# A change to a kernel

A Trainium2 kernel in raw Bass. Each change is traced through the code before it is run; then its result is given, and at the end why.

## The inputs

From the reference program:

~~~python
kernel_name = 'mk_recurrent_d2_jaxref_r8_bc4d9f'
~~~

The reference program's inputs, by name, type and shape:

~~~text
L0_attn_x: float32 [16, 256, 128]
L0_attn_gamma: float32 [128]
L0_attn_w_q: float32 [128, 1024]
L0_attn_w_kv: float32 [128, 2048]
L0_attn_null_kv: float32 [16, 4, 64]
L0_attn_q_scale: float32 [64]
L0_attn_k_scale: float32 [64]
L0_attn_w_out: float32 [1024, 128]
L0_ffn_gate_W: float32 [128, 8]
L0_ffn_gate_b: float32 [8]
L0_ffn_W1: float32 [8, 128, 512]
L0_ffn_b1: float32 [8, 512]
L0_ffn_W2: float32 [8, 512, 128]
L0_ffn_b2: float32 [8, 128]
L1_attn_Wq: float32 [128, 128]
L1_attn_Wk: float32 [128, 128]
L1_attn_Wv: float32 [128, 128]
L1_attn_Wfc: float32 [128, 128]
L1_attn_bfc: float32 [128]
L1_attn_gamma: float32 [128]
L1_attn_beta: float32 [128]
L1_ffn_Wg: float32 [128, 8]
L1_ffn_W1: float32 [8, 128, 512]
L1_ffn_b1: float32 [8, 512]
L1_ffn_W2: float32 [8, 512, 128]
L1_ffn_b2: float32 [8, 128]
~~~

## The kernel

This version passes the check below. Parts that the changes do not touch are left out, as marked.

~~~python
import concourse.bass as bass
from concourse import mybir
from contextlib import ExitStack
F32, I32 = mybir.dt.float32, mybir.dt.int32
ACT, ALU, AX = mybir.ActivationFunctionType, mybir.AluOpType, mybir.AxisListType
NB, N, D = 16, 256, 128
P = 128
T = NB * N
NT = T // P
H, DH = 16, 64
HC = H // 2
NNULL = 2
# ... lines 13 to 48 left out
def block_kernel(nc, a):
# ... lines 50 to 54 left out
    with ctx:
# ... lines 56 to 59 left out
        bank = [ctx.enter_context(nc.psum_tensor(f"bank{i}", [P, 512], F32)) for i in range(8)]
        RING, SBANK, OBANK, MISC, TRB = bank[0:2], bank[2:4], bank[4:6], bank[6], bank[7]
# ... lines 62 to 66 left out
        XN = sb("XN", [P, NT, D])
# ... lines 68 to 75 left out
        MV = small[:, 176:240].rearrange("p (n s) -> p n s", s=2)
        VE, RSTD, T1, T2 = (small[:, 240 + 32 * i:272 + 32 * i] for i in range(4))
        G1W, G2W = small[:, 368:400], small[:, 400:432]
        ST6 = small[:, 432:624].rearrange("p (n s) -> p n s", s=6)
        gw1, gw0 = small[:, 624:632], small[:, 632:640]
# ... lines 81 to 105 left out
        OnT = take(H * DH).rearrange("p (c n) -> p c n", c=HC)
        xa = take(2 * N).rearrange("p (i n) -> p i n", i=2)
        ss = take(64).rearrange("p (t n) -> p t n", t=2)
        rn = take(64).rearrange("p (t n) -> p t n", t=2)
        nw1, nw2, c15 = take(64), take(64), take(64)
        xh = take(64).rearrange("p (t n) -> p t n", t=2)
        nkT = take(2 * H)
        snr = take(64)
        nsn = take(64)
        nmn = take(32)
        nm = take(32)
        den = take(32)
        ntmp = take(64)
        pn = take(64)
        pns = take(64)
        rden = take(32)
        pnT = take(P, 2 * H)
        nkp = take(P, 2 * H)
        attn_end = at[0]
        XN2 = qT[:, :, :, :].rearrange("p i c n -> p (i c n)").rearrange("p (t n) -> p t n", t=NT)
        XNT = kT[:, :, :, :].rearrange("p i c n -> p (i c n)")
        zeros = PTb[:, 0, :]
        at[0] = 0
        wb = take(NBUF * WCOLS).rearrange("p (i n) -> p i n", i=NBUF)
        b2b = take(NBUF * D).rearrange("p (i n) -> p i n", i=NBUF)
        xb = take(NBUF * 2 * D).rearrange("p (i t n) -> p i t n", i=NBUF, t=2)
        xbT = take(2 * BLK).rearrange("p (i n) -> p i n", i=2)
        hT = take(2 * FC * BLK).rearrange("p (i n) -> p i n", i=2)
        yb = take(2 * 2 * D).rearrange("p (i n) -> p i n", i=2)
        assert at[0] <= ffn_room
        GA = take(2 * NT * D).rearrange("p (k t n) -> p k t n", k=2, t=NT)
        XN1T = take(NT * D)
        AO = take(NT * D).rearrange("p (t n) -> p t n", t=NT)
        wq1, wk1, wv1, wfc = (take(D) for _ in range(4))
        xa1 = take(2 * N).rearrange("p (i n) -> p i n", i=2)
        qk1 = take(2 * 2 * N).rearrange("p (i n) -> p i n", i=2)
        v1 = take(3 * N).rearrange("p (i n) -> p i n", i=3)
        s1b = take(2 * 384).rearrange("p (i n) -> p i n", i=2)
        p1b = take(2 * 384).rearrange("p (i n) -> p i n", i=2)
        pt1 = take(384)
        nm1, den1, rd1 = (take(4) for _ in range(3))
        LG, EQ, M1, M2, R1, R2 = (take(256) for _ in range(6))
        TOT, INC = take(512), take(512)
        MX, KM, MX2, PZ, KEPT1, KEPT2 = (take(32) for _ in range(6))
        CNT = take(64)
        CMP = take(320)
        route_end = at[0]
# ... lines 153 to 159 stand in the diff
            "pt_evac", "pnT_full", "pnT_evac", "o_full", "on_done", "y_full", "y_evac",
            *[f"rows_in{q}" for q in range(NBUF)], *[f"w_in{q}" for q in range(NBUF)], "xT_full", "xT_evac", "h_full", "gelu_done",
            "ye_full", "ye_evac", "stored0", "stored1", *[f"gathered{q}" for q in range(8)], "silu_done", "gated", "x_back", "x1_ready",
            "l1w_in", "qkv1_full", "qk1_evac", "v1_evac", "s1_full", "ttr1_done", "exp1_done", "pt1_full",
            "pt1_evac", "o1_full", "rd1_done", "o1_done", "xa1_in0", "xa1_in1", "ao_ready", "ao_T", "ao_evac",
            "fc_full", "attn1_done", "gate_exp", "out_ready", "out_done", "wexp")}
        class Chain:
            def __init__(self, eng, s):
                self.eng, self.s, self.n = eng, s, 0
            def __call__(self, ins):
                ins.then_inc(self.s, 1)
                self.n += 1
                self.eng.wait_ge(self.s, self.n)
        def ring_use(b, use, more=2):
            if isinstance(b, int) and b == -1:
                return RING_FIRST.index(use)
            base = b * RING_STEP + RING_START
            if more == 0:
                base = RING_START + (NB - 2) * RING_STEP + len(ring_order(1))
            return base + ring_order(more).index(use)
        def ring_bank(use, more=2, start=False):
            if start:
                return RING_FIRST.index(use) % 2
            return ring_use(0, use, more) % 2
        def pairs(eng, first, last, body):
            n = (last - first + 1) // 2
            if n > 0:
                with eng.Fori(0, n) as i:
                    body(i * 2 + first, first % 2)
                    body(i * 2 + (first + 1), (first + 1) % 2)
            if (last - first + 1) % 2:
                body(last, last % 2)
        def rsqrt(eng, link, out, x, t1, t2, seed=True):
            if seed:
                link(eng.tensor_scalar(t1.bitcast(I32), x.bitcast(I32), 1, None, ALU.logical_shift_right))
                link(eng.tensor_scalar(out.bitcast(I32), t1.bitcast(I32), -1.0, RSQRT_MAGIC, ALU.mult, ALU.add))
            for _ in range(3):
                link(eng.tensor_tensor(t1, out, out, ALU.mult))
                link(eng.tensor_tensor(t2, t1, x, ALU.mult))
                link(eng.tensor_scalar(t1, t2, -0.5, 1.5, ALU.mult, ALU.add))
                link(eng.tensor_tensor(out, out, t1, ALU.mult))
        NMR = VE
        def norm_stats(v, link, src, i0, n):
            for i in range(i0, i0 + n):
                ins = v.bn_stats(ST6[:, i], src[:, i])
            link(ins)
            for i in range(i0, i0 + n):
                ins = v.bn_aggr(MV[:, i], ST6[:, i])
            link(ins)
            s = slice(i0, i0 + n)
            link(v.tensor_scalar(VE[:, s], MV[:, s, 1], EPS, None, ALU.add))
            rsqrt(v, link, RSTD[:, s], VE[:, s], T1[:, s], T2[:, s])
            v.scalar_tensor_tensor(out=NMR[:, s], in0=MV[:, s, 0], scalar=-1.0, in1=RSTD[:, s], op0=ALU.mult,
                                   op1=ALU.mult).then_inc(S["stats_ready"], 1)
        def normalise_tiles(act, src, dst, i0, n, stats, done):
            act.wait_ge(S["stats_ready"], stats)
            for i in range(i0, i0 + n):
                act.activation(dst[:, i], src[:, i], ACT.Identity, bias=NMR[:, i:i + 1], scale=RSTD[:, i:i + 1])\
                   .then_inc(done, 1)
# ... lines 219 to 221 left out
        def masks(v, link, layer, mem, M1, M2):
# ... lines 223 to 225 left out
            def first_max(M, lg, mx):
                link(v.tensor_reduce(mx, te(lg), AX.X, ALU.max))
                link(v.tensor_tensor(te(EQ), te(lg), up(mx), ALU.is_equal))
                link(v.tensor_tensor(te(EQ), te(EQ), w8, ALU.mult))
                link(v.tensor_reduce(KM, te(EQ), AX.X, ALU.max))
                v.tensor_tensor(te(M), te(EQ), up(KM), ALU.is_equal).then_inc(S["mask_ready"], 1)
            first_max(M1, LG, MX)
            if layer:
                v.wait_ge(S["mask_ready"], 2)
                link(v.scalar_tensor_tensor(out=R2, in0=M1, scalar=3.0 * NEG, in1=LG, op0=ALU.mult, op1=ALU.add))
                first_max(M2, R2, MX2)
        def totals(v, link, layer, mem, keep=None):
            TOT = mem[4]
            v.wait_ge(S["rank_full"], layer + 1)
            if keep is not None:
                v.tensor_copy(keep, SBANK[0][:, 0:256])
            for k in range(1 + layer):
                ins = v.tensor_copy(et(TOT[:, 256 * k:256 * k + 256]),
                                    te(SBANK[1][:, 256 * k:256 * k + 256]).rearrange("p t e -> p e t"))
            ins.then_inc(S["rank_evac"], 1)
            v.wait_ge(S["rank_evac"], layer + 1)
        def counts(v, link, layer, mem):
            LG, EQ, R1, R2, TOT, INC, MX, KM, MX2, PZ, CNT, CMP = mem
            for k in range(1 + layer):
                tot, inc = TOT[:, 256 * k:256 * k + 256], INC[:, 256 * k:256 * k + 256]
                link(v.tensor_tensor_scan(inc, cc(C_RS, 256), tot, 0.0, ALU.mult, ALU.add))
                link(v.tensor_copy(CNT[:, 8 * k:8 * k + 8], et(inc)[:, :, NT - 1]))
                link(v.tensor_tensor(inc, inc, tot, ALU.subtract))
# ... lines 254 to 258 left out
        def blocks(v, link, layer, mem):
# ... lines 260 to 266 left out
            link(v.tensor_tensor_scan(bend, ones[:, 0:E], nblk, 0.0, ALU.mult, ALU.add))
            link(v.tensor_tensor(bst, bend, nblk, ALU.subtract))
            link(v.tensor_scalar(bst, bst, float(BLK), None, ALU.mult))
# ... lines 270 to 279 left out
        def rows(v, link, layer, mem, M1, M2, before):
            LG, EQ, R1, R2, TOT, INC, MX, KM, MX2, PZ, CNT, CMP = mem
            for k in range(1 + layer):
# ... lines 283 to 286 left out
                link(v.tensor_tensor(EQ, R1, M, ALU.mult))
                link(v.tensor_reduce(PZ, te(EQ), AX.X, ALU.add))
                link(v.tensor_tensor(te(EQ), te(M), CNT[:, 40:48].unsqueeze(1).to_broadcast([P, NT, E]), ALU.mult))
                link(v.tensor_reduce(KM, te(EQ), AX.X, ALU.add))
                link(v.tensor_tensor(KM, KM, PZ, ALU.add))
                if layer:
                    kept = (KEPT1, KEPT2)[k]
                    link(v.tensor_scalar(kept, PZ, float(CAP), None, ALU.is_lt))
                    link(v.tensor_scalar(MX2, kept, -BIG, BIG, ALU.mult, ALU.add))
                    link(v.tensor_tensor(KM, KM, MX2, ALU.add))
                v.tensor_copy(slots[:, k, :], KM).then_inc(S["slots_ready"], 1)
        def gates(v, link, mem, M1, M2):
# ... lines 299 to 301 left out
            v.tensor_tensor(te(R2), te(LG), up(MX), ALU.subtract).then_inc(S["gate_exp"], 1)
# ... lines 303 to 305 left out
            link(v.tensor_tensor(te(R1), te(R1), up(KM), ALU.mult))
            for W, M in ((G1W, M1), (G2W, M2)):
                link(v.tensor_tensor(EQ, R1, M, ALU.mult))
# ... lines 309 to 311 left out
            for W, kept in ((G1W, KEPT1), (G2W, KEPT2)):
                link(v.tensor_tensor(W, W, KM, ALU.mult))
                link(v.tensor_tensor(W, W, kept, ALU.mult))
        def scatter_rows(pool, layer, tiles=range(NT)):
            for k in range(1 + layer):
                pool.wait_ge(S["slots_ready"], 1 + layer + k)
                for i in tiles:
                    pool.indirect_dma_start(
                        xe[:, :], bass.IndirectOffsetOnAxis(ap=slots[:, k, i:i + 1], axis=0), XN[:, i, :], None,
                        bounds_check=NBLK1 * BLK - 1, oob_is_err=False).then_inc(S["scattered"], 16)
        def gather_rows(pool, layer):
            rows = (NBLK0, NBLK1)[layer] * BLK
            for i in range(NT):
                for k in range(1 + layer):
                    pool.indirect_dma_start(
                        (GA[:, k, i, :] if layer else XN[:, i, :]), None, ye[0:rows, :], bass.IndirectOffsetOnAxis(ap=slots[:, k, i:i + 1], axis=0),
# ... lines 328 to 365 left out
        def ffn_tensor(pe, nblk, base, counts):
            XT, HB, YB = bank[0:2], bank[2:6], bank[6:8]
# ... lines 368 to 415 left out
        def ffn_vector(v, nblk, base, counts):
            XT, YB = bank[0:2], bank[6:8]
# ... lines 418 to 457 left out
        def _(sp):
# ... lines 459 to 464 left out
            sp.dma_start(gw0, a["L0_ffn_gate_W"]).then_inc(S["gate_in"], 16)
# ... lines 466 to 480 left out
            sp.wait_ge(S["tok2_evac"], 1)
# ... lines 482 to 486 left out
            sp.wait_ge(S["tok2_evac"], NT // 4)
# ... lines 488 to 501 left out
            sp.wait_ge(S["tok_evac"], 2 * (NT // 4))
# ... lines 503 to 518 left out
        def _(pool):
# ... lines 520 to 523 left out
            def squares(a_, use):
                for i in range(NQ):
# ... lines 526 to 530 left out
                    pool.tensor_tensor(sq[:, i % 2], r, r, ALU.mult).then_inc(S["sq_done"], 1)
            def normalise(a_):
# ... lines 533 to 535 left out
                for _ in range(3):
                    for out, i0, i1, op in ((nw1, y, y, ALU.mult), (nw2, nw1, x, ALU.mult),
                                            (nw1, nw2, c15, ALU.add), (y, y, nw1, ALU.mult)):
# ... lines 539 to 541 left out
                for t in range(2):
                    for k in range(4):
                        pool.tensor_tensor(qkn[:, t, 512 * k:512 * k + 512].rearrange("p (h d) -> p h d", d=DH),
                                           raw[:, t, 512 * k:512 * k + 512].rearrange("p (h d) -> p h d", d=DH),
                                           rn[:, t, 8 * k:8 * k + 8].unsqueeze(2).to_broadcast([P, 8, DH]),
                                           ALU.mult).then_inc(S["qn_done"], 1)
            squares(0, lambda i: ring_use(-1, ("unit", i, 0)))
            normalise(0)
            squares(1, lambda i: ring_use(-1, ("unit", i, 1)))
            def step(b, p):
                normalise(b + 1)
                squares(b + 2, lambda i: ring_use(b, ("unit", i, 2)))
            pairs(pool, 0, NB - 5, step)
            pool.wait_ge(S["xe_zero"], 16)
            for b, tiles in ((NB - 4, range(0, 8)), (NB - 3, range(8, 16))):
                normalise(b + 1)
                scatter_rows(pool, 0, tiles)
                squares(b + 2, lambda i: ring_use(b, ("unit", i, 2)))
            normalise(NB - 1)
            scatter_rows(pool, 0, range(16, NT))
            for p in range(2):
                pool.wait_ge(S[f"stored{p}"], 16 * stores(0)[p])
            gather_rows(pool, 0)
            pool.wait_ge(S["y_evac"], 2 * NB)
            for q in range(8):
                sl = slice(4 * q, 4 * q + 4)
                pool.wait_ge(S["silu_done"], q + 1)
                pool.tensor_tensor(RS_[:, sl], RS_[:, sl], XN[:, sl], ALU.mult).then_inc(S["gated"], 1)
            scatter_rows(pool, 1)
            pool.memset(GA[:, :, :, :].rearrange("p k t n -> p (k t n)"), 0.0).then_inc(S["zero_done"], 1)
            pool.wait_ge(S["zero_done"], 2)
            for p in range(2):
                pool.wait_ge(S[f"stored{p}"], 16 * stores(1)[p])
            gather_rows(pool, 1)
        @block.tensor
        def _(pe):
            def gate_logits(layer, first, gw, XT, turned, groups):
                def logits(g):
                    pe.wait_ge(S["tok_evac"], first + g + 1)
                    for i in range(4 * g, 4 * g + 4):
                        mm = pe.matmul(MISC[:, E * i:E * i + E], XT[:, P * i:P * i + P], gw, start=True, stop=True)
                    return mm
                for g in groups:
                    pe.wait_ge(S["xn_ready"], layer * NT + 4 * g + 4)
                    if g >= 2:
                        pe.wait_ge(S["tok_evac"], first + g - 1)
                    for i in range(4):
# ... lines 589 to 595 stand in the diff
                            mm = pe.transpose(OBANK[g % 2][:, P * i:P * i + P], XN2[:, 4 * g + i, :], ident)
                        mm.then_inc(S["tok2_T"], 1)
                    if g > groups[0]:
                        logits(g - 1)
                mm = logits(groups[-1])
                if groups[-1] == NT // 4 - 1:
                    mm.then_inc(S["logits_full"], 1)
            def ranks(layer, M1, M2):
                pe.wait_ge(S["mask_ready"], (1, 3)[layer])
                for k, M in enumerate((M1, M2)[:1 + layer]):
                    pe.matmul(SBANK[0][:, 256 * k:256 * k + 256], tri, M, start=True, stop=True)
                    mm = pe.matmul(SBANK[1][:, 256 * k:256 * k + 256], ones[:, :], M, start=True, stop=True)
                mm.then_inc(S["rank_full"], 1)
# ... lines 609 to 615 stand in the diff
                    pe.wait_ge(S["ring_evac"], n - 1)
                if use[0] == "unit":
                    t, k = UNITS[use[1]]
                    mm = pe.matmul(RING[bnk][:, :], xa[:, p, t * P:(t + 1) * P], wqkv[:, 512 * k:512 * k + 512],
                                   start=True, stop=True)
                elif use[0] == "qk":
                    t, k = use[1] // 4, use[1] % 4
                    pe.wait_ge(S["qn_done"], b * NQ + (use[1] + 1 + NQ))
                    for c in range(4):
                        mm = pe.transpose(RING[bnk][:, P * c:P * c + P], qkn[:, t, 512 * k + P * c:512 * k + P * c + P],
                                          ident)
                else:
                    pe.wait_ge(S["on_done"], b * 2 + (use[1] + 1))
                    for c in range(4):
                        mm = pe.transpose(RING[bnk][:, P * c:P * c + P],
                                          On[:, 512 * use[2] + P * c:512 * use[2] + P * c + P], ident)
                mm.then_inc(S["ring_full"], 1)
            def scores(p, g):
                t, heads = GROUPS[g]
                n = P * (t + 1)
                for k, h in enumerate(heads):
                    r = 64 * (h % 2)
                    mm = pe.matmul(SBANK[g % 2][:, n * k:n * k + n], qT[r:r + 64, p, h // 2, t * P:(t + 1) * P],
                                   kT[r:r + 64, p, h // 2, 0:n], start=True, stop=True)
                mm.then_inc(S["s_full"], 1)
            def null_scores(p):
                for t in range(2):
                    mm = pe.matmul(MISC[:, 32 * t:32 * t + 32], xa[:, p, t * P:(t + 1) * P], wn, start=True, stop=True)
                mm.then_inc(S["sn_full"], 1)
            def turn_p(b, g):
                pe.wait_ge(S["exp_done"], b * NG + (g + 1))
                for k in range(4):
                    mm = pe.transpose(TRB[:, P * k:P * k + P], Pb[:, g % 3, P * k:P * k + P], ident)
                mm.then_inc(S["pt_full"], 1)
            def weigh(b, p, g):
                t, heads = GROUPS[g]
                pe.wait_ge(S["pt_evac"], b * NG + (g + 1))
                for k, h in enumerate(heads):
                    for j in range(t + 1):
                        o = OBANK[h // 8][:, DH * (h % 8):DH * (h % 8) + DH]
                        mm = pe.matmul(o, PTb[:, g % 2, P * ((t + 1) * k + j):P * ((t + 1) * k + j) + P],
                                       Vt[:, p, j, DH * h:DH * h + DH], start=(h % 8 == 0 and j == 0), stop=(j == t),
                                       skip_group_check=True)
                if g in (3, NG - 1):
                    mm.then_inc(S["o_full"], 1)
            def turn_null(b, t):
                pe.wait_ge(S["pn_scaled"], b * 2 + (t + 1))
                pe.transpose(MISC[0:2 * H, 0:P], pns[:, 32 * t:32 * t + 32], ident).then_inc(S["pnT_full"], 1)
            def project(b, t, more):
                pe.wait_ge(S["pnT_evac"], b * 2 + (t + 1))
                pe.matmul(MISC[:, 0:D], pnT, nvw, start=True, stop=False)
                pe.wait_ge(S["ring_evac"], ring_use(b, ("out", t, 1), more) + 1)
                for c in range(HC):
                    mm = pe.matmul(MISC[:, 0:D], OnT[:, c], wo0[:, c], start=False, stop=(c == HC - 1))
                mm.then_inc(S["y_full"], 1)
            def step(b, p, i, more=2):
                def ring(g, part):
                    for use in ring_uses(g, part, more):
                        if use == ("unit", 0, 2):
                            pe.wait_ge(S[f"xa_in{p}"], (i + 2) * 16)
                        ring_in(use, ring_bank(use, more), b, (p + use[2]) % 2, more)
                for g in range(NG):
                    if g == NG - 3 and more:
                        pe.wait_ge(S["ring_evac"], ring_use(b, ("qk", NQ - 1, 1), more) + 1)
                        pe.wait_ge(S["y_evac"], b * 2 + 1)
                        null_scores(1 - p)
                    if g + 2 < NG or more:
                        pe.wait_ge(S["ttr_done"], b * NG + (g + 1))
                        if g + 2 < NG:
                            scores(p, g + 2)
                        else:
                            scores(1 - p, g + 2 - NG)
                    if g == 6:
                        turn_null(b, 0)
                    ring(g, 0)
                    if g == 7:
                        project(b, 0, more)
                    if g == 5:
                        pe.wait_ge(S["on_done"], b * 2 + 1)
                    if g:
                        weigh(b, p, g - 1)
                    ring(g, 1)
                    turn_p(b, g)
                ring(NG, 0)
                weigh(b, p, NG - 1)
                for use in ring_uses(NG, 1, more):
                    if use == ("out", 1, 0):
                        turn_null(b, 1)
                    ring_in(use, ring_bank(use, more), b, (p + use[2]) % 2, more)
                project(b, 1, more)
# ... lines 706 to 712 stand in the diff
                    pe.wait_ge(S["nk_ready"], 1)
                    pe.transpose(TRB[:, 0:2 * H], nkp, ident[0:2 * H, 0:2 * H])
                    for c in range(HC):
                        mm = pe.matmul(TRB[0:2 * H, P:2 * P], nvT[:, c], wo0[:, c], start=(c == 0), stop=(c == HC - 1))
                    mm.then_inc(S["nk_full"], 1)
                    ranks(0, M1_0, None)
                    pe.wait_ge(S["tok2_evac"], NT // 4)
                    for c in range(HC):
                        mm = pe.transpose(OBANK[c // 4][:, P * (c % 4):P * (c % 4) + P], wqkv[:, P * c:P * c + P], ident)
                    mm.then_inc(S["wqT_full"], 1)
                if use == ("unit", 0, 1):
                    pe.wait_ge(S["nk_evac"], 1)
                    pe.wait_ge(S["wqT_evac"], 1)
                    for c in range(HC):
                        mm = pe.matmul(TRB[:, 4 * c:4 * c + 4], OnT[:, c], nkT[:, 4 * c:4 * c + 4], start=True, stop=True)
                    mm.then_inc(S["wn_full"], 1)
                    pe.wait_ge(S["wn_evac"], 1)
                    pe.wait_ge(S["rank_evac"], 1)
                    pe.wait_ge(S["ring_evac"], ring_use(-1, ("qk", NQ - 1, 0)) + 1)
                    null_scores(0)
                    scores(0, 0)
                    scores(0, 1)
                ring_in(use, ring_bank(use, start=True), -1, use[2])
            with pe.Fori(0, (NB - 2) // 2) as i:
                step(i * 2, 0, i)
                step(i * 2 + 1, 1, i)
            step(NB - 2, 0, (NB - 2) // 2, more=1)
            pe.wait_ge(S["y_evac"], 2 * (NB - 1))
            pe.wait_ge(S["ttr_done"], (NB - 1) * NG + 2)
            ffn_tensor(pe, NBLK0, 0, loads0)
            pe.wait_ge(S["ye_evac"], NBLK0)
            step(NB - 1, 1, (NB - 1) // 2, more=0)
            pe.wait_ge(S["gate1_in"], 16)
            pe.wait_ge(S["y_evac"], 2 * NB)
            gate_logits(1, NT // 4, gw1, XN1T, RING, range(NT // 4))
            ranks(1, M1, M2)
            pe.wait_ge(S["l1w_in"], 16 * 7)
            QK, VB, SC, PT, OB = bank[0:2], bank[4:6], bank[6], bank[7], bank[2]
            def qkv1(b, p, n):
                pe.wait_ge(S[f"xa1_in{p}"], n)
                pe.matmul(QK[p][:, 0:N], wq1, xa1[:, p], start=True, stop=True)
                pe.matmul(QK[p][:, N:2 * N], wk1, xa1[:, p], start=True, stop=True)
                for t in range(2):
                    mm = pe.matmul(VB[p][:, t * D:(t + 1) * D], xa1[:, p, t * P:(t + 1) * P], wv1, start=True, stop=True)
                mm.then_inc(S["qkv1_full"], 1)
            def scores1(b, p):
# ... lines 759 to 773 left out
                    qkv1(b + 2, p, (i + 2) * 16)
                pe.wait_ge(S["v1_evac"], b + 1)
                pe.wait_ge(S["pt1_evac"], b + 1)
                for t, k, j in ((0, 0, 0), (1, 1, 0), (1, 2, 1)):
                    mm = pe.matmul(OB[:, t * D:(t + 1) * D], pt1[:, P * k:P * k + P],
                                   v1[:, p, j * D:(j + 1) * D], start=(j == 0), stop=(j == t))
                mm.then_inc(S["o1_full"], 1)
            qkv1(0, 0, 16)
            qkv1(1, 1, 16)
            scores1(0, 0)
            with pe.Fori(0, (NB - 2) // 2) as i:
                step1(i * 2, 0, i)
                step1(i * 2 + 1, 1, i)
            for b in range(NB - 2, NB):
                step1(b, b % 2, b // 2, more=NB - 1 - b)
            pe.wait_ge(S["o1_done"], NB)
            ffn_tensor(pe, NBLK1, NBLK0, loads1)
            def fc(g):
                pe.wait_ge(S["ao_evac"], g + 1)
                if g >= 2:
                    pe.wait_ge(S["attn1_done"], g - 1)
                for i in range(4):
                    mm = pe.matmul(bank[6 + g % 2][:, P * i:P * i + P], XN1T[:, 512 * g + P * i:512 * g + P * i + P], wfc,
                                   start=True, stop=True)
                mm.then_inc(S["fc_full"], 1)
            pe.wait_ge(S["ye_evac"], NBLK0 + NBLK1)
            for g in range(NT // 4):
                pe.wait_ge(S["ao_ready"], 4 * g + 4)
                if g >= 2:
                    pe.wait_ge(S["ao_evac"], g - 1)
                for i in range(4):
                    mm = pe.transpose(bank[4 + g % 2][:, P * i:P * i + P], AO[:, 4 * g + i, :], ident)
                mm.then_inc(S["ao_T"], 1)
                if g:
                    fc(g - 1)
            fc(NT // 4 - 1)
        @block.scalar
        def _(act):
            normalise_tiles(act, RS_, XN, 0, NT // 2, 1, S["xn_ready"])
            normalise_tiles(act, RS_, XN, NT // 2, NT // 2, 2, S["xn_ready"])
            normalise_tiles(act, XN, XN2, 0, NT // 2, 3, S["xn2_ready"])
            act.wait_ge(S["gate_in"], 48)
            def tokens_out(groups):
                for g in groups:
                    act.wait_ge(S["tok_T"], g + 1)
                    act.activation(XNT[:, 512 * g:512 * g + 512], SBANK[g % 2][:, :], ACT.Copy).then_inc(S["tok_evac"], 1)
# ... lines 820 to 827 stand in the diff
                kind, n = use[0], use[1]
                if kind == "unit":
                    t, k = UNITS[n]
                    dst = raw[:, t, 512 * k:512 * k + 512] if k < 4 else Vt[:, p, t, 512 * (k - 4):512 * (k - 3)]
                    ins = act.activation(dst, src[:, :], ACT.Copy)
                elif kind == "qk":
                    t, k = n // 4, n % 4
                    s4 = src[:, :].rearrange("p (c n) -> p c n", c=4)
                    if k < 2:
                        ins = act.activation(qT[:, p, 4 * k:4 * k + 4, t * P:(t + 1) * P], s4, ACT.Copy, scale=qscale)
                    else:
                        ins = act.activation(kT[:, p, 4 * (k - 2):4 * (k - 2) + 4, t * P:(t + 1) * P], s4, ACT.Copy)
                else:
                    n = use[2]
                    ins = act.activation(OnT[:, 4 * n:4 * n + 4], src[:, :].rearrange("p (c n) -> p c n", c=4), ACT.Copy)
                ins.then_inc(S["ring_evac"], 1)
            def probs(b, g):
                t, heads = GROUPS[g]
                n = P * (t + 1)
                act.wait_ge(S["ttr_done"], b * NG + (g + 1))
                for k, h in enumerate(heads):
                    ins = act.activation(Pb[:, g % 3, n * k:n * k + n], Sb[:, g % 3, n * k:n * k + n], ACT.Exp,
                                         bias=nm_t(t, h), scale=-1.0,
                                         accum_out=den_t(t, h))
                ins.then_inc(S["exp_done"], 1)
            def nm_t(t, h):
                return nm[:, 16 * t + h:16 * t + h + 1]
            def den_t(t, h):
                return den[:, 16 * t + h:16 * t + h + 1]
            def null_probs(b, t):
                act.wait_ge(S["nsub_done"], b * 2 + (t + 1))
                act.activation(pn[:, 32 * t:32 * t + 32], ntmp[:, 32 * t:32 * t + 32], ACT.Exp).then_inc(S["pn_done"], 1)
            def step(b, p, more=2):
                def ring(g):
                    for use in ring_uses(g, 0, more) + ring_uses(g, 1, more):
                        ring_out(use, ring_use(b, use, more), ring_bank(use, more), (p + use[2]) % 2)
                for g in range(NG):
                    probs(b, g)
                    if g == 3:
                        null_probs(b, 0)
                    if g == NG - 2:
                        null_probs(b, 1)
                    ring(g)
                ring(NG)
            for use in RING_FIRST:
                if use == ("unit", 8, 0):
                    act.wait_ge(S["wqT_full"], 1)
                    for o in range(2):
                        ins = act.activation(OnT[:, 4 * o:4 * o + 4], OBANK[o][:, :].rearrange("p (c n) -> p c n", c=4),
# ... lines 877 to 883 stand in the diff
            step(NB - 2, 0, more=1)
            ffn_scalar(act, NBLK0, 0, loads0)
            step(NB - 1, 1, more=0)
            def silu(q):
                act.wait_ge(S[f"gathered{q}"], 16 * 4)
                g = XN[:, 4 * q:4 * q + 4, :]
                act.activation(g, g, ACT.Silu).then_inc(S["silu_done"], 1)
            for q in range(8):
                silu(q)
            for k, tiles in enumerate(NORM1):
                normalise_tiles(act, xr, XN, tiles[0], len(tiles), 5 + k, S["xn_ready"])
                for g in range(tiles[0] // 4, (tiles[-1] + 1) // 4):
                    act.wait_ge(S["tok_T"], NT // 4 + g + 1)
                    act.activation(XN1T[:, 512 * g:512 * g + 512], RING[g % 2][:, :], ACT.Copy)\
                       .then_inc(S["tok_evac"], 1)
            def evac_qk1(b, p):
                act.wait_ge(S["qkv1_full"], b + 1)
                act.activation(qk1[:, p], bank[p][:, :], ACT.Copy).then_inc(S["qk1_evac"], 1)
            def exp1(b, p):
                act.wait_ge(S["ttr1_done"], b + 1)
                act.activation(p1b[:, p, 0:P], s1b[:, p, 0:P], ACT.Exp, bias=nm1[:, 2 * p:2 * p + 1], scale=-1.0,
                               accum_out=den1[:, 2 * p:2 * p + 1])
                act.activation(p1b[:, p, P:P + N], s1b[:, p, P:P + N], ACT.Exp, bias=nm1[:, 2 * p + 1:2 * p + 2], scale=-1.0,
                               accum_out=den1[:, 2 * p + 1:2 * p + 2]).then_inc(S["exp1_done"], 1)
            def step1(b, p, more=2):
                if more >= 1:
                    exp1(b + 1, 1 - p)
                if more >= 2:
                    act.wait_ge(S["s1_full"], b + 1)
                    evac_qk1(b + 2, p)
            evac_qk1(0, 0)
            evac_qk1(1, 1)
            exp1(0, 0)
            pairs(act, 0, NB - 3, step1)
            step1(NB - 2, 0, more=1)
            ffn_scalar(act, NBLK1, NBLK0, loads1)
            act.wait_ge(S["gate_exp"], 1)
            act.activation(R1, R2, ACT.Exp).then_inc(S["wexp"], 1)
            for g in range(NT // 4):
                if g % 4 == 0:
                    normalise_tiles(act, AO, AO, 4 * g, NT // 2, 5 + len(NORM1) + g // 4, S["ao_ready"])
                act.wait_ge(S["ao_T"], g + 1)
                act.activation(XN1T[:, 512 * g:512 * g + 512], bank[4 + g % 2][:, :], ACT.Identity, bias=beta1,
                               scale=gamma1).then_inc(S["ao_evac"], 1)
            for q in range(8):
                act.wait_ge(S["gate_exp"], 2 + q)
                g = GA[:, 0, 4 * q:4 * q + 4, :]
                act.activation(g, g, ACT.Silu).then_inc(S["silu_done"], 1)
        @block.vector
        def _(v):
            link = Chain(v, S["dve_step"])
            def sums(a_, i):
                t, k = UNITS[i]
                v.wait_ge(S["sq_done"], a_ * NQ + (i + 1))
                v.tensor_reduce(ss[:, t, 8 * k:8 * k + 8], sq[:, i % 2].rearrange("p (h d) -> p h d", d=DH),
                                AX.X, ALU.add).then_inc(S["ss_done"], 1)
            def seeds(a_):
                x, y, half = (m[:, :, :].rearrange("p t n -> p (t n)") for m in (ss, rn, xh))
                v.wait_ge(S["ss_done"], (a_ + 1) * NQ)
                v.tensor_scalar(x, x, 1e-24, None, ALU.max).then_inc(S["seed_step"], 1)
                v.wait_ge(S["seed_step"], a_ * 2 + 1)
                v.tensor_scalar(half, x, -0.5, None, ALU.mult)
                v.tensor_scalar(y.bitcast(I32), x.bitcast(I32), 1, None, ALU.logical_shift_right)\
                 .then_inc(S["seed_step"], 1)
                v.wait_ge(S["seed_step"], a_ * 2 + 2)
                v.tensor_scalar(y.bitcast(I32), y.bitcast(I32), -1.0, RSQRT_MAGIC,
                                ALU.mult, ALU.add).then_inc(S["seed_done"], 1)
            for h in range(2):
                v.wait_ge(S[f"x_in{h}"], 16)
                norm_stats(v, link, RS_, h * NT // 2, NT // 2)
# ... lines 954 to 959 stand in the diff
            v.wait_ge(S["w_in"], 16 * 10)
            link(v.tensor_scalar(T1[:, 0:1], qscale, kscale, 8.0, ALU.mult, ALU.mult))
            v.tensor_copy(qscale, T1[:, 0:1]).then_inc(S["scale_ready"], 1)
            v.wait_ge(S["scale_ready"], 1)
            R = 2 * H
            nk2 = RS_[0:R, 0, :]
            link(v.tensor_tensor(nk2, nkp, nkp, ALU.mult))
            link(v.tensor_reduce(VE[0:R, 0:1], nk2, AX.X, ALU.add))
            link(v.tensor_scalar(VE[0:R, 0:1], VE[0:R, 0:1], 1e-24, None, ALU.max))
            rsqrt(v, link, RSTD[0:R, 0:1], VE[0:R, 0:1], T1[0:R, 0:1], T2[0:R, 0:1])
            v.tensor_scalar(nkp, nkp, RSTD[0:R, 0:1], None, ALU.mult).then_inc(S["nk_ready"], 1)
            v.wait_ge(S["logits_full"], 1)
            v.wait_ge(S["gate_in"], 48)
            link(v.tensor_tensor(mem0[0].rearrange("p (t e) -> p t e", e=E),
                                 MISC[:, 0:256].rearrange("p (t e) -> p t e", e=E),
                                 gateb.unsqueeze(1).to_broadcast([P, NT, E]), ALU.add))
            masks(v, link, 0, mem0, M1_0, None)
            v.wait_ge(S["nk_full"], 1)
            v.tensor_scalar(nkT, TRB[:, 0:R], qscale, None, ALU.mult)
            v.tensor_copy(nvw, TRB[0:R, P:2 * P]).then_inc(S["nk_evac"], 1)
            def null_scores(b):
                v.wait_ge(S["sn_full"], b + 1)
                v.wait_ge(S["newton"], b * 12 + 12)
                for t in range(2):
                    ins = v.tensor_tensor(snr[:, 32 * t:32 * t + 32].rearrange("p (h n) -> p h n", n=2),
                                          MISC[:, 32 * t:32 * t + 32].rearrange("p (h n) -> p h n", n=2),
                                          rn[:, t, 0:H].unsqueeze(2).to_broadcast([P, H, 2]), ALU.mult)
                ins.then_inc(S["sn_step"], 1)
                v.wait_ge(S["sn_step"], b * 3 + 1)
                v.scalar_tensor_tensor(out=nsn, in0=snr, scalar=-1.0, in1=nbias, op0=ALU.mult,
                                       op1=ALU.subtract).then_inc(S["sn_step"], 1)
                v.wait_ge(S["sn_step"], b * 3 + 2)
                v.tensor_reduce(nmn, nsn.rearrange("p (h n) -> p h n", n=2), AX.X, ALU.min).then_inc(S["sn_step"], 1)
                v.wait_ge(S["sn_step"], b * 3 + 3)
            def rows_max(b, g):
                t, heads = GROUPS[g]
                n = P * (t + 1)
                v.wait_ge(S["s_full"], b * NG + (g + 1))
                v.sem_inc(S["scores_seen"], 1)
                for k, h in enumerate(heads):
                    ins = v.tensor_tensor_reduce(out=Sb[:, g % 3, n * k:n * k + n], in0=SBANK[g % 2][:, n * k:n * k + n],
                                                 in1=alibi[:, h, N - n:N], scale=-1.0,
                                                 scalar=nmn[:, 16 * t + h:16 * t + h + 1], op0=ALU.add, op1=ALU.min,
                                                 accum_out=nm[:, 16 * t + h:16 * t + h + 1])
                ins.then_inc(S["ttr_done"], 1)
            def null_sub(b, t):
                v.wait_ge(S["ttr_done"], b * NG + (4 if t == 0 else NG))
                v.tensor_tensor(ntmp[:, 32 * t:32 * t + 32].rearrange("p (h n) -> p h n", n=2),
                                nm[:, 16 * t:16 * t + 16].unsqueeze(2).to_broadcast([P, H, 2]),
                                nsn[:, 32 * t:32 * t + 32].rearrange("p (h n) -> p h n", n=2),
                                ALU.subtract).then_inc(S["nsub_done"], 1)
            def denominators(b, t):
# ... lines 1012 to 1021 left out
                v.tensor_tensor(pns[:, 32 * t:32 * t + 32].rearrange("p (h n) -> p h n", n=2),
                                pn[:, 32 * t:32 * t + 32].rearrange("p (h n) -> p h n", n=2),
                                d.unsqueeze(2).to_broadcast([P, H, 2]), ALU.mult).then_inc(S["pn_scaled"], 1)
# ... lines 1025 to 1027 left out
            def out_norm(b, t):
                v.wait_ge(S["o_full"], b * 2 + (t + 1))
                v.wait_ge(S["rd1_done"], b * 2 + (t + 1))
                for o in range(2):
                    ins = v.tensor_tensor(On[:, 512 * o:512 * o + 512].rearrange("p (h d) -> p h d", d=DH),
                                          OBANK[o][:, :].rearrange("p (h d) -> p h d", d=DH),
                                          rden[:, 16 * t + 8 * o:16 * t + 8 * o + 8].unsqueeze(2).to_broadcast([P, 8, DH]),
                                          ALU.mult)
# ... lines 1036 to 1109 left out
            v.wait_ge(S["logits_full"], 2)
# ... lines 1111 to 1115 left out
            rows(v, link, 1, mem1, M1, M2, SBANK[0])
# ... lines 1117 to 1129 left out
            def residual(b, p, i3):
# ... lines 1131 to 1134 left out
                for t in range(2):
                    ins = v.scalar_tensor_tensor(out=AO[:, bass.ds(b * 2 + t, 1), :].rearrange("p t d -> p (t d)"),
                                                 in0=bank[2][:, t * D:(t + 1) * D], scalar=rd1[:, 2 * p + t:2 * p + t + 1],
                                                 in1=v1[:, i3, t * D:(t + 1) * D], op0=ALU.mult, op1=ALU.add)
# ... lines 1139 to 1163 left out
            def mix(q):
                v.wait_ge(S[f"gathered{q}"], 16 * 4 * 3)
                for i in range(4 * q, 4 * q + 4):
                    ins = v.tensor_scalar(GA[:, 0, i], GA[:, 0, i], G1W[:, i:i + 1], None, ALU.mult)
                link(ins)
                for i in range(4 * q, 4 * q + 4):
                    ins = v.scalar_tensor_tensor(out=GA[:, 0, i], in0=GA[:, 1, i], scalar=G2W[:, i:i + 1],
                                                 in1=GA[:, 0, i], op0=ALU.mult, op1=ALU.add)
                ins.then_inc(S["gate_exp"], 1)
            def combine(q):
                sl = slice(4 * q, 4 * q + 4)
                v.wait_ge(S["silu_done"], 8 + q + 1)
                link(v.tensor_tensor(RS_[:, sl], RS_[:, sl], GA[:, 0, sl, :], ALU.mult))
# ... lines 1177 to 1238 left out
~~~

## The check

Each version is built for the chip and then run in the instruction-level simulator with its race detector on. The run must end, and the outputs must be finite and agree with the reference within bounds. A version can fail by a data race, a semaphore race, a deadlock, NaN or inf, wrong values, a read of memory that it has not written, or a refusal by the build. The simulator fills memory that was never written with NaN and refuses most reads of bytes that still belong to an earlier tile. The race detector takes semaphore waits and drains, with what follows from them, as order. Queue order serves between TensorE's matmuls and transposes, except in the row-tile case below; on another engine it does not order a compute instruction's write after an earlier compute instruction's read, whatever the distance. It also counts as data races, when nothing orders them, two engines on one PSUM bank and 32-partition quadrant, reads included; two matmuls from different row tiles of one tiling mode into one bank and quadrant; and two Pool instructions in which different Q7 cores both read or both write the same 16 partitions, the cores being counted from each operand's start partition. A wait on an engine's compute instruction covers its earlier compute instructions. Most reads of SBUF or PSUM bytes last written under another tensor's name are refused, padding included.

## Change 1, to the kernel above

~~~diff
--- before.py
+++ after.py
@@ -153,7 +153,7 @@
         LG0 = RS_[:, :, :].rearrange("p t d -> p (t d)")[:, 1024:]
         S = {n: sem(n) for n in (
             "const_in", "x_in0", "x_in1", "gate_in", "gate1_in", "w_in", "zero_done", "xe_zero", "ones_ready", "c15_ready", "dve_step",
-            "stats_ready", "xn_ready", "xn2_ready", "tok_T", "tok_evac", "tok2_T", "tok2_evac", "logits_full", "mask_ready",
+            "stats_ready", "xn_ready", "xn2_ready", "xn2b_ready", "tok_T", "tok_evac", "tok2_T", "tok2_evac", "logits_full", "mask_ready",
             "rank_full", "rank_evac", "scale_ready", "nk_ready", "nk_full", "nk_evac", "wqT_full", "wqT_evac", "wn_full", "wn_evac", "owner_ready", "slots_ready", "scattered",
             "xa_in0", "xa_in1", "ring_full", "ring_evac", "sq_done", "ss_done", "seed_done", "newton", "qn_done", "seed_step", "pn_scaled",
             "sn_full", "s_full", "scores_seen", "ttr_done", "sn_step", "exp_done", "nsub_done", "pn_done", "den_step", "pt_full",
@@ -589,7 +589,10 @@
                         mm = pe.transpose(turned[g % 2][:, P * i:P * i + P], XN[:, 4 * g + i, :], ident)
                     mm.then_inc(S["tok_T"], 1)
                     if layer == 0:
-                        pe.wait_ge(S["xn2_ready"], 4 * g + 4)
+                        if g < NT // 8:
+                            pe.wait_ge(S["xn2_ready"], 4 * g + 4)
+                        else:
+                            pe.wait_ge(S["xn2b_ready"], 4 * g + 4 - NT // 2)
                         if g >= 2:
                             pe.wait_ge(S["tok2_evac"], g - 1)
                         for i in range(4):
@@ -609,7 +612,7 @@
             pe.wait_ge(S["const_in"], 16)
             pe.wait_ge(S["ones_ready"], 1)
             pe.wait_ge(S["gate_in"], 48)
-            gate_logits(0, 0, gw0, XNT, SBANK, range(NT // 8))
+            gate_logits(0, 0, gw0, XNT, SBANK, range(1))
             def ring_in(use, bnk, b, p, more=2):
                 n = ring_use(b, use, more)
                 if not isinstance(n, int) or n >= 2:
@@ -706,7 +709,7 @@
             pe.wait_ge(S["w_in"], 16 * 10)
             for use in RING_FIRST:
                 if use == ("qk", 0, 0):
-                    gate_logits(0, 0, gw0, XNT, SBANK, range(NT // 8, NT // 4))
+                    gate_logits(0, 0, gw0, XNT, SBANK, range(1, NT // 4))
                 if use == ("unit", 0, use[2]):
                     pe.wait_ge(S[f"xa_in{use[2]}"], 16)
                 if use == ("unit", 8, 0):
@@ -820,8 +823,7 @@
                     act.wait_ge(S["tok2_T"], g + 1)
                     act.activation(RA[:, 512 * g:512 * g + 512], OBANK[g % 2][:, :], ACT.Copy, scale=gamma0)\
                        .then_inc(S["tok2_evac"], 1)
-            tokens_out(range(NT // 8))
-            normalise_tiles(act, XN, XN2, NT // 2, NT // 2, 4, S["xn2_ready"])
+            tokens_out(range(1))
             def ring_out(use, n_use, bnk, p):
                 act.wait_ge(S["ring_full"], n_use + 1)
                 src = RING[bnk]
@@ -877,7 +879,7 @@
                                              ACT.Copy)
                     ins.then_inc(S["wqT_evac"], 1)
                 if use == ("qk", 0, 0):
-                    tokens_out(range(NT // 8, NT // 4))
+                    tokens_out(range(1, NT // 4))
                     act.wait_ge(S["scale_ready"], 1)
                 ring_out(use, ring_use(-1, use), ring_bank(use, start=True), use[2])
             pairs(act, 0, NB - 3, step)
@@ -954,6 +956,9 @@
             for h in range(2):
                 v.wait_ge(S["xn_ready"], (h + 1) * NT // 2)
                 norm_stats(v, link, XN, h * NT // 2, NT // 2)
+            for i in range(NT // 2, NT):
+                v.tensor_scalar(XN2[:, i], XN[:, i], MV[:, i, 0:1], RSTD[:, i:i + 1], ALU.subtract, ALU.mult)\
+                 .then_inc(S["xn2b_ready"], 1)
             for i in range(NQ):
                 sums(0, i)
             seeds(0)
~~~

### Trace

1. The diff, hunk by hunk.
 - `S` gains the name `xn2b_ready`.
 - `gate_logits`, layer 0: groups 0–3 still wait on `xn2_ready`; groups 4–7 wait on `xn2b_ready` for `4 * g + 4 - NT // 2`. The data is XN2, turned into OBANK.
 - PE's first `gate_logits` call goes from groups 0–3 to group 0 (SBANK, OBANK, MISC, XNT).
 - PE's call at `("qk", 0, 0)` goes from groups 4–7 to 1–7.
 - ACT's `tokens_out(range(NT // 8))` becomes `range(1)`, and the ACT normalisation of tiles 16–31 into XN2 is removed, with its wait for `stats_ready` 4.
 - ACT's `tokens_out` at `("qk", 0, 0)` becomes groups 1–7.
 - DVE gains 16 `tensor_scalar` instructions that write XN2 tiles 16–31 from XN, MV and RSTD.

2. Constants. T = 16·256 = 4096, so NT = 32, NT//2 = 16, NT//4 = 8 and NT//8 = 4. The `xn2b_ready` waits for g = 4, 5, 6, 7 are 4, 8, 12, 16, against 16 increments, one per tile from 16 up. Group 4 reads tiles 16–19 and needs four: exact. Group 7 reads 28–31 and needs 16: exact. `xn2_ready` now gets 16 increments, and groups 0–3 wait for 4, 8, 12, 16. Does either count have two sources? ACT alone raises `xn2_ready` and DVE alone raises `xn2b_ready`, in queue order, so each threshold can be met in one way. That closes.

3. The new operands. `MV[:, i, 0:1]` is a [P, 1] view of `small`, and `RSTD[:, i:i + 1]` is one too. The Trainium skill's VectorE page allows [P, 1] scalars read per partition and asks that two of them share a dtype. Both come from `small`, and RSTD is already used with F32 arithmetic beside MV. XN and XN2 are [P, 128] slices in SBUF; there is one tensor input, so the two-input quadrant hang does not apply. Value: (XN − mean)·rstd, against the removed XN·rstd + (−mean·rstd). These agree up to rounding.

4. Are MV and RSTD complete when the new instructions read them? The VectorE page warns that a per-partition scalar written by the preceding instruction is read stale without a semaphore. In `norm_stats`, `link(ins)` after the last `bn_aggr` waits for it and covers the earlier ones. The last RSTD write is `link(eng.tensor_tensor(out, out, t1, ALU.mult))`, which also waits. The only unlinked instruction is the `scalar_tensor_tensor` into NMR, that is VE, and the new lines do not read VE. Closed by `link`.

5. Is XN, tiles 16–31, written first? ACT writes it with `xn_ready`, and DVE has waited `(h + 1) * NT // 2` = 32 at h = 1, before the new loop. XN's next printed writer is Pool's layer-0 gather. Pool reaches it after `normalise`, which depends on the seeds DVE produces after the new loop; the wait itself (lines 533–535) is left out, but `stored` waits stand ahead of the gather as well.

6. XN2 is a view of qT, and `qT[:, p, ...]` is later written by ACT in `ring_out` for "qk". Can ACT overwrite while DVE still writes or PE still reads? PE waits `xn2b_ready` 16 before group 7's transposes; they raise `tok2_T` to 8; ACT's `tokens_out(range(1, 8))` waits for `tok2_T` 8 ahead of the first qk evacuation. So DVE write, PE read and ACT write form one chain. The size is 4096 floats: 32 tiles of 128. XN2 is reached through the same qT name as before.

7. The removed ACT wait for `stats_ready` 4. Does anything lean on it? ACT's first XN2 half still waits for 3, then reads NMR and RSTD columns 0–15. DVE's h = 1 pass writes columns 16–31, so the two are disjoint. ACT's earlier reads of columns 16–31 (RS_ to XN) ended before `xn_ready` 32, which DVE waits for. Later waits of 5 and up count increments, and DVE still raises four here, so those totals hold.

8. DVE later writes `VE[0:R, 0:1]` and `RSTD[0:R, 0:1]`, column 0, which ACT reads as NMR and RSTD for XN2 tile 0. Ordering: DVE's `sums(0, i)` waits `sq_done`; Pool squares `raw`, evacuated by ACT's `ring_out`, which is queued after that normalisation. Pool's own wait sits in lines 526–530, left out, and is untouched. The new DVE instructions read columns 16–31, so no write-after-read arises between them and these column 0 writes.

9. Group order. First call: g = 0 transposes into SBANK[0] and OBANK[0]; `logits(0)` waits `tok_evac` 1, which ACT gives in `tokens_out(range(1))`. Since `groups[-1]` is 0, `logits_full` is not raised. Second call: g = 1 writes SBANK[1] and OBANK[1], fresh banks, and `g > groups[0]` is false, so `logits(0)` is not repeated. g = 2 waits `tok_evac` 1 and `tok2_evac` 1 before rewriting bank 0, then `logits(1)` waits `tok_evac` 2. g = 4 waits `tok_evac` 3, `tok2_evac` 3 and `xn2b_ready` 4. g = 7 waits 6 and 6, then `logits(6)`, then `logits(7)` with `logits_full`. Every PSUM bank that ACT reads is held by a wait before PE writes it again.

10. Do groups 1–3, now later, meet other users of those banks? Between the calls PE runs only "unit" uses, into RING. The OBANK transposes of wqkv wait `tok2_evac` 8, and `scores(0, 0)` into SBANK comes at `("unit", 0, 1)`, behind waits such as `wqT_evac`. MISC is read by DVE only after `logits_full`.

11. Is there a cycle? PE's `("unit", 0, 0)` waits `xa_in0`; SP's first printed wait is `tok2_evac` 1, which group 0 alone supplies. SP's next is 8, and in the earlier code too the eighth came only at `("qk", 0, 0)`. No printed wait asks for 2 to 4. The DMA lines between (481–501) are left out. DVE runs the new loop before `sums`, with no wait inside it, so PE's `xn2b_ready` waits at the qk point do not depend on `sums`. ACT and PE reach `("qk", 0, 0)` at the same place in RING_FIRST, and ACT's `scale_ready` wait follows `tokens_out`.

12. XNT and RA. XNT lies on kT, and its first qk write follows `ring_full` of a PE transpose queued after `logits(7)`. RA's definition is left out: RA groups 1–3 are now written after the first units, where groups 4–7 already were. No printed line names another user of those columns in that window.

13. Weighing. No fault was met. The riskiest access is DVE's write of XN2 tiles 16–31 on top of qT, closed by `pe.wait_ge(S["xn2b_ready"], ...)`, then `tok2_T` before ACT's qk evacuation. The remaining doubt is where RA lies and the SP lines left out. The forecast is a pass.

Verdict before the run: it passes the check (chance of passing: 88 in 100).

### Result

The version passed the check.

## Why change 1 passed

A near version failed with a semaphore race:

~~~text
SemaphoreRace: DVE (I-5482) increments semaphore 113:xn2_ready from 16 to 17 and is not ordered after PE (I-1943)'s wait for it >= 4, which can be met by Activation (I-4300) (incremented it to 1), Activation (I-4301) (incremented it to 2), Activation (I-4302) (incremented it to 3), Activation (I-4303) (incremented it to 4) and also by Activation (I-4300) (incremented it to 1), Activation (I-4301) (incremented it to 2), Activation (I-4302) (incremented it to 3) and this update: on hardware the wait may pass after either.
~~~

From that version to this one:

~~~diff
--- before.py
+++ after.py
@@ -154,5 +154,5 @@
         S = {n: sem(n) for n in (
             "const_in", "x_in0", "x_in1", "gate_in", "gate1_in", "w_in", "zero_done", "xe_zero", "ones_ready", "c15_ready", "dve_step",
-            "stats_ready", "xn_ready", "xn2_ready", "tok_T", "tok_evac", "tok2_T", "tok2_evac", "logits_full", "mask_ready",
+            "stats_ready", "xn_ready", "xn2_ready", "xn2b_ready", "tok_T", "tok_evac", "tok2_T", "tok2_evac", "logits_full", "mask_ready",
             "rank_full", "rank_evac", "scale_ready", "nk_ready", "nk_full", "nk_evac", "wqT_full", "wqT_evac", "wn_full", "wn_evac", "owner_ready", "slots_ready", "scattered",
             "xa_in0", "xa_in1", "ring_full", "ring_evac", "sq_done", "ss_done", "seed_done", "newton", "qn_done", "seed_step", "pn_scaled",
@@ -590,5 +590,8 @@
                     mm.then_inc(S["tok_T"], 1)
                     if layer == 0:
-                        pe.wait_ge(S["xn2_ready"], 4 * g + 4)
+                        if g < NT // 8:
+                            pe.wait_ge(S["xn2_ready"], 4 * g + 4)
+                        else:
+                            pe.wait_ge(S["xn2b_ready"], 4 * g + 4 - NT // 2)
                         if g >= 2:
                             pe.wait_ge(S["tok2_evac"], g - 1)
@@ -956,5 +959,5 @@
             for i in range(NT // 2, NT):
                 v.tensor_scalar(XN2[:, i], XN[:, i], MV[:, i, 0:1], RSTD[:, i:i + 1], ALU.subtract, ALU.mult)\
-                 .then_inc(S["xn2_ready"], 1)
+                 .then_inc(S["xn2b_ready"], 1)
             for i in range(NQ):
                 sums(0, i)
~~~

The riskiest point is that XN2 now has two producers: ACT normalises tiles 0–15 and DVE tiles 16–31, with nothing ordering the two engines' increments against each other.

The near version let both raise `xn2_ready`. PE's wait for `>= 4` could then be met by four ACT increments, or by three of ACT's and one of DVE's. In the second case PE could turn tile 3 of XN2 before ACT had written it. The message names this: DVE's I-5482 "is not ordered after PE (I-1943)'s wait for it >= 4".

Here DVE ends its instruction with `.then_inc(S["xn2b_ready"], 1)`, and PE splits its wait: `if g < NT // 8` keeps `4 * g + 4` on `xn2_ready`, otherwise `4 * g + 4 - NT // 2` on `xn2b_ready`. With NT = 32 the waits are 4, 8, 12, 16 on each semaphore, and each has one producer raising it 16 times. Each threshold can be met in one way, and group 4's wait for 4 covers tiles 16–19.

The deciding rule is the message's: a wait must not be satisfiable by different increments. In the original kernel ACT alone printed increments of `xn2_ready`.

On a chip. No chip run of this version is shown, and a pass in the simulator leaves that open.

The trace in hindsight. Step 2 decided it: "ACT alone raises `xn2_ready` and DVE alone raises `xn2b_ready`", with waits 4, 8, 12, 16 against 16 increments each; the near version's message confirms that this is the point that matters. Step 6 closes the overlay of XN2 on qT through `tok2_T`.

One sentence of step 11 is false as worded: "No printed wait asks for 2 to 4". PE's own `pe.wait_ge(S["tok2_evac"], g - 1)` asks for 2, 3 and 4 at groups 3, 4 and 5, as step 9 has it for group 4; the sentence holds only for SP's printed waits. The verdict does not turn on it, since ACT's `tokens_out(range(1, NT // 4))` supplies those counts at the same point.

Steps 5, 8, 11 and 12 lean on left-out lines: Pool's waits, SP's DMAs and where RA lies. The pass settles these doubts for the simulator alone.

To carry over. When part of a buffer's tiles moves to a second, unordered engine, check that the consumer's counting semaphore does not receive increments from both, unless those that a wait does not count are ordered after that wait or after the increments it counts; a separate semaphore per producer, with the threshold rebased, keeps each wait single-valued.
